# A change to a kernel

A Trainium2 kernel in raw Bass. Each change is traced through the code before it is run; then its result is given, and at the end why.

## The inputs

From the reference program:

~~~python
kernel_name = 'mk_adj_seq_d2_adj_r2_020cd6'
~~~

The reference program's inputs, by name, type and shape:

~~~text
x: float32 [64, 128, 256]
adj: int32 [64, 128, 128]
L0_gnn_ln1_g: float32 [256]
L0_gnn_ln1_b: float32 [256]
L0_gnn_ln2_g: float32 [256]
L0_gnn_ln2_b: float32 [256]
L0_gnn_wq: float32 [256, 256]
L0_gnn_bq: float32 [256]
L0_gnn_wk: float32 [256, 256]
L0_gnn_bk: float32 [256]
L0_gnn_wv: float32 [256, 256]
L0_gnn_bv: float32 [256]
L0_gnn_wo: float32 [256, 256]
L0_gnn_bo: float32 [256]
L0_gnn_w1: float32 [256, 1024]
L0_gnn_b1: float32 [1024]
L0_gnn_w2: float32 [1024, 256]
L0_gnn_b2: float32 [256]
L1_gnn_Wq: float32 [256, 256]
L1_gnn_bq: float32 [256]
L1_gnn_Wk: float32 [256, 256]
L1_gnn_bk: float32 [256]
L1_gnn_Wv: float32 [256, 256]
L1_gnn_bv: float32 [256]
L1_gnn_gamma: float32 [256]
L1_gnn_beta: float32 [256]
~~~

## The kernel

This version passes the check below. Parts that the changes do not touch are left out, as marked.

~~~python
import concourse.bass as bass
from concourse import mybir
from contextlib import ExitStack
F32 = mybir.dt.float32
F32R = mybir.dt.float32r
I32 = mybir.dt.int32
ALU = mybir.AluOpType
ACT = mybir.ActivationFunctionType
B, N, F = 64, 128, 256
H = 8
D = F // H
FF = 4 * F
G = 4
GROUPS = B // G
KH = F // 128
MC = FF // 128
GN = G * N
GF = G * F
PAIR = 2
ROUNDS = 4
SLOTS = 2 * ROUNDS
HOPS = 4
ALPHA = 0.1
# ... lines 24 to 27 left out
QSCALE = 1.0 / float(D) ** 0.5
# ... lines 29 to 35 left out
def graph_transformer(nc, x, adj, vec_cols, vec_rows, wq, wk, wv, wo, w1, w2, hwq, hwk, hwv, out):
# ... lines 37 to 39 left out
    def sb(stack, name, shape, dt=F32):
        return stack.enter_context(nc.sbuf_tensor(name, shape, dt))
    def sem(name):
        return outer.enter_context(nc.semaphore(name))
# ... lines 44 to 48 left out
    with outer:
        bank = [outer.enter_context(nc.psum_tensor(f"bank{i}", [128, 512], F32)) for i in range(8)]
        acts = sb(outer, "acts", [128, GROUPS * GF])
# ... lines 52 to 64 left out
        xn = sb(outer, "xn", [128, G, F])
        xnT = tuple(sb(outer, f"xnT_{p}", [128, KH, GN], F32R) for p in ("hi", "lo"))
        def split_weight(stack, name, shape):
            return tuple(sb(stack, f"{name}_{part}", shape, F32R) for part in ("hi", "lo"))
        wq_s = split_weight(outer, "wq", [128, KH, F])
        wk_s = split_weight(outer, "wk", [128, KH, F])
        wv_s = split_weight(outer, "wv", [128, KH, F])
# ... lines 72 to 91 left out
        m_t_ready = sem("m_t_ready")
        m_hi_ready = sem("m_hi_ready")
        m_lo_ready = sem("m_lo_ready")
        up_ready = sem("up_ready")
        down_done = sem("down_done")
# ... lines 97 to 103 stand in the diff
        tr = bank[4:6]
        def mlp_norm_stats(dve, g):
            for j in range(G):
                last = nc.vector.bn_stats(stats[:, j, :], acts[:, bass.ds(g * GF + j * F, F)])
# ... lines 108 to 126 left out
        def mlp_transpose(pe, g):
            pe.wait_ge(m_normed, g + 1)
            for half in range(KH):
# ... lines 130 to 132 left out
                last.then_inc(m_t_ready, 1)
# ... lines 134 to 139 left out
        def mlp_add_down(dve, g):
            dve.wait_ge(b2_added, g + 1)
            dve.wait_ge(down_done, g * MC + MC)
            for i in range(2):
                where = acts[:, bass.ds(g * GF + i * PAIR * F, PAIR * F)]
                nc.vector.tensor_tensor(where, bank[6 + i][:, :], where, ALU.add).then_inc(x2_added, 1)
        def mlp_split_high(act, g):
            for half in range(KH):
                act.wait_ge(m_t_ready, g * 2 + half + 1)
                nc.scalar.activation(xnT[0][:, half, :], tr[half][:, :], ACT.Copy).then_inc(m_hi_ready, 1)
        def split_low(dve, g, hi_ready, lo_ready):
            for half in range(KH):
# ... lines 152 to 157 stand in the diff
                    last = nc.tensor.transpose(lin[half][:, j * N:(j + 1) * N],
                                               xn[:, j, half * 128:(half + 1) * 128], ident[:, :])
                last.then_inc(proj_ready, 1)
            def feature_major(which, half):
# ... lines 162 to 165 left out
                last.then_inc(proj_ready, 1)
            def node_major(which, pair):
# ... lines 168 to 174 left out
                last.then_inc(proj_ready, 1)
# ... lines 176 to 187 left out
        def attention_phase():
            s = ExitStack()
            with s:
# ... lines 191 to 194 left out
                qT = [sb(s, f"qT{i}", [128, KH, GN]) for i in range(2)]
# ... lines 196 to 204 left out
                score_bank, pt_bank, lin = bank[0:2], bank[2:4], bank[4:6]
# ... lines 206 to 235 left out
                resid_ready = sem("resid_ready")
# ... lines 237 to 241 left out
                proj_ready = sem("proj_ready")
# ... lines 243 to 250 left out
                pt_copied = sem("pt_copied")
# ... lines 252 to 272 left out
                cur_units_at = {6: (0, 1), 7: (2, 3)}
                prev_units_at = {1: (4,), 2: (5,), 3: (6, 7)}
# ... lines 275 to 277 left out
                def _(sp):
                    def load(g, par):
                        sp.dma_start(xin[par][:, :, :], x[g, :, :, :]).then_inc(x_loaded[par], 16)
                        sp.dma_start(adj_sb[par][:, :, :], adj[g, :, :, :]).then_inc(adj_loaded[par], 16)
# ... lines 282 to 292 left out
                def _(pool):
# ... lines 294 to 300 left out
                    def root(g):
                        wait_apart(pool, moments_ready, g + 1, pool_waits)
                        nc.gpsimd.tensor_scalar(var_eps[:, :], moments[:, :, 1], EPS, None, ALU.add)\
                            .then_inc(var_ready, 1)
                        pool.wait_ge(var_ready, g + 1)
                        nc.gpsimd.tensor_tensor(rstd[:, :], var_eps[:, :], neg_half[:, :], ALU.pow)\
                            .then_inc(rstd_ready, 1)
                    def mask(g, par, early, step):
# ... lines 309 to 330 left out
                    def normalise_round(g, slot):
                        pair, r = slot // ROUNDS, slot % ROUNDS
                        pool.wait_ge(shares_ready, g * SLOTS + slot + 1)
                        part = probs[pair][:, :, r:H:4, :]
# ... lines 335 to 385 left out
                    def transpose_probs(g, unit, early):
                        graph, half = unit // 2, unit % 2
                        pair = graph // PAIR
                        if unit % 4 == 0:
                            pe.wait_ge(normalised, g * SLOTS + ROUNDS * pair + ROUNDS)
                        if not early:
                            pe.wait_ge(pt_copied, g * SLOTS + unit - 1)
                        for c in range(4):
                            last = nc.tensor.transpose(pt_bank[unit % 2][:, c * N:(c + 1) * N],
                                                       probs[pair][:, graph % PAIR, 4 * half + c, :], ident[:, :])
                        last.then_inc(pt_ready, 1)
# ... lines 397 to 504 left out
                def _(act):
# ... lines 506 to 513 left out
                    def project(g, par, chunk, early):
# ... lines 515 to 518 left out
                        elif chunk < 4:
# ... lines 520 to 522 left out
                            nc.scalar.activation(qT[par][:, h, :], lin[h][:, :], ACT.Identity,
                                                 scale=-QSCALE, bias=q_bias[:, h:h + 1])\
# ... lines 525 to 542 left out
                    def copy_probs(g, unit, early):
                        act.wait_ge(pt_ready, g * SLOTS + unit + 1)
                        if not early:
                            act.wait_ge(pv_ready, g * SLOTS + unit - 1)
                        nc.scalar.activation(probsT[unit % 2][:, :], pt_bank[unit % 2][:, :], ACT.Copy)\
                            .then_inc(pt_copied, 1)
# ... lines 549 to 573 left out
                def _(dve):
# ... lines 575 to 592 left out
                    def mask_round(g, par, slot, early):
# ... lines 594 to 673 left out
                    def fold_biases():
# ... lines 675 to 677 left out
                        nc.vector.tensor_tensor(q_bias[:, :], fold_bank[:, fold_at["wq"]:fold_at["wq"] + KH],
                                                cols[:, COLS["bq"]], ALU.add).then_inc(col_biases_ready, 1)
                        nc.vector.tensor_tensor(cv[:, :], fold_bank[:, fold_at["wv"]:fold_at["wv"] + KH],
                                                cols[:, COLS["bv"]], ALU.add).then_inc(cv_ready, 1)
# ... lines 682 to 703 left out
                    def group(g, par, cur, prev, nxt):
                        for slot in range(SLOTS):
# ... lines 706 to 722 left out
                            if cur and not nxt and slot == 1:
                                dve.wait_ge(proj_ready, GROUPS * 8 - 6)
# ... lines 725 to 739 left out
                            if cur and not prev and slot == 3:
                                dve.wait_ge(fold_ready, 1)
                                nc.vector.tensor_tensor(b1_folded[:, :], wo_bank[:, 0:MC], cols[:, COLS["b1"]],
                                                        ALU.add).then_inc(b1_ready, 1)
                    run(dve, group)
        def mlp_phase():
            s = ExitStack()
            with s:
# ... lines 748 to 772 left out
                def _(pool):
                    def group(g, prev, nxt):
                        pool.wait_ge(m_normed, g + 1)
                        where = group_acts(g).rearrange("p (j f) -> p j f", j=G)
                        nc.gpsimd.tensor_tensor(where, where, row("b2").unsqueeze(1).broadcast_to([128, G, F]),
                                                ALU.add).then_inc(b2_added, 1)
                        if nxt:
                            mlp_root(pool, g + 1)
# ... lines 781 to 787 stand in the diff
                        if not early:
                            pe.wait_ge(gelu_done, g * MC + m - RING + 1)
                        mlp_up(g, m)
                    def down_chunk(g, m, early):
                        pe.wait_ge(hid_split, g * MC + m + 1)
                        if m == 0 and not early:
                            pe.wait_ge(x2_added, g * 2)
# ... lines 795 to 802 left out
                    def group(g, prev, nxt):
# ... lines 804 to 807 left out
                                down_chunk(g, m - 2, early=not prev)
# ... lines 809 to 815 stand in the diff
                            down_chunk(g, m, early=False)
                    run(pe, group)
                @block.scalar
                def _(act):
                    def group(g, prev, nxt):
# ... lines 821 to 828 left out
                        else:
                            for half in range(KH):
                                act.wait_ge(h_proj_ready, half + 1)
# ... lines 832 to 835 left out
                def _(dve):
# ... lines 837 to 845 left out
                    def group(g, prev, nxt):
                        for m in range(MC):
# ... lines 848 to 853 left out
                                mlp_norm_stats(dve, g + 1)
# ... lines 855 to 864 stand in the diff
                            split_low(dve, 0, h_hi_ready, h_lo_ready)
                    def refill_weight(i):
                        hi, lo = (wq_s, wk_s, wv_s)[i]
# ... lines 868 to 873 left out
        def hop_phase():
            s = ExitStack()
            with s:
# ... lines 877 to 883 stand in the diff
                z0 = [sb(s, f"z0{i}", [128, G, F]) for i in range(2)]
                z0_part = [sb(s, f"z0_part{i}", [128, G, F]) for i in range(2)]
                resid = [sb(s, f"resid{i}", [128, G, F]) for i in range(2)]
                probs = [sb(s, f"h_probs{i}", [128, PAIR, H, N]) for i in range(2)]
                least = [sb(s, f"h_least{i}", [128, PAIR * H]) for i in range(2)]
# ... lines 889 to 896 stand in the diff
                dve_waits = sem("h_dve_waits")
# ... lines 898 to 902 left out
                resid_ready = sem("h_resid_ready")
                proj_ready, hi_ready, lo_ready = h_proj_ready, h_hi_ready, h_lo_ready
# ... lines 905 to 907 left out
                round_kept = sem("round_kept")
                round_masked = sem("h_round_masked")
                exp_done = sem("h_exp_done")
                pt_ready = sem("h_pt_ready")
# ... lines 912 to 934 stand in the diff
                    return g * 8 + (8 if par else 16)
                def run(engine, group, drain):
                    group(0, 0, cur=True, prev=False, nxt=True, tail=False)
                    group(1, 1, cur=True, prev=True, nxt=True, tail=False)
                    for i in range(1, GROUPS // 2 - 1):
                        group(i * 2, 0, cur=True, prev=True, nxt=True, tail=True)
                        group(i * 2 + 1, 1, cur=True, prev=True, nxt=True, tail=True)
                    group(GROUPS - 2, 0, cur=True, prev=True, nxt=True, tail=True)
# ... lines 943 to 952 stand in the diff
                    def load(g, par):
                        sp.dma_start(adj_sb[par][:, :, :], adj[g, :, :, :]).then_inc(adj_loaded[par], 16)
                    def store(g, pair):
                        sp.wait_ge(y_ready, g * 2 + pair + 1)
                        sp.dma_start(out[g, :, PAIR * pair:PAIR * (pair + 1), :], y[pair][:, :, :])\
                            .then_inc(y_free[pair], 16)
                    load(0, 0)
                    load(1, 1)
                    for pair in range(2):
                        sp.sem_inc(y_free[pair], 16)
                    def group(g, par, more):
                        if more:
                            sp.wait_ge(mask_ready, g + 1)
                            load(g + 2, par)
                        for pair in range(2):
                            store(g, pair)
                    for i in range(0, GROUPS // 2 - 1):
                        group(i * 2, 0, True)
                        group(i * 2 + 1, 1, True)
                    group(GROUPS - 2, 0, False)
                    group(GROUPS - 1, 1, False)
                    for pair in range(2):
                        sp.wait_ge(y_free[pair], 16 * (GROUPS + 1))
                @block.gpsimd
                def _(pool):
                    def mask(g, par, early):
                        if not early:
                            pool.wait_ge(round_masked, (g - 1) * SLOTS)
                        wait_apart(pool, adj_loaded[par], loaded(g, par), pool_waits)
                        nc.gpsimd.tensor_scalar(fill[par][:, :, :], adj_sb[par][:, :, :], 0.0, HOP_MASK,
                                                ALU.is_equal, ALU.mult).then_inc(fill_ready, 1)
                        wait_apart(pool, fill_ready, g + 1, pool_waits)
                        nc.gpsimd.tensor_scalar(keep[par][:, :, :], fill[par][:, :, :], -1.0 / HOP_MASK, 1.0,
# ... lines 986 to 999 stand in the diff
                        pair, r = slot // ROUNDS, slot % ROUNDS
                        pool.wait_ge(shares_ready, n + 1)
                        part = probs[pair][:, :, r:H:4, :]
                        nc.gpsimd.tensor_tensor(
                            part, part, shares[slot % 2][:, :, :].unsqueeze(3)
                            .broadcast_to([128, PAIR, KH, N]), ALU.mult).then_inc(normalised, 1)
                    def root(n):
                        wait_apart(pool, moments_ready, n + 1, pool_waits)
                        nc.gpsimd.tensor_scalar(var_eps[:, 0:PAIR], moments[:, 0:PAIR, 1], EPS, None, ALU.add)\
                            .then_inc(var_ready, 1)
                        pool.wait_ge(var_ready, n + 1)
                        nc.gpsimd.tensor_tensor(rstd[:, 0:PAIR], var_eps[:, 0:PAIR], neg_half[:, 0:PAIR], ALU.pow)\
                            .then_inc(rstd_ready, 1)
                    mask(0, 0, early=True)
                    def group(g, par, cur, prev, nxt, tail):
                        for slot in range(SLOTS):
                            if prev and slot == 0:
# ... lines 1017 to 1044 stand in the diff
                        elif chunk == 1:
                            if not first:
# ... lines 1047 to 1057 left out
                    def scores(g, par, slot, early):
                        if slot == 0:
                            pe.wait_ge(proj_copied, g * 4 + 4)
                        if not early:
                            pe.wait_ge(round_kept, g * SLOTS + slot)
                        score_rounds(score_bank, qT[par], kT[par], slot // ROUNDS, slot % ROUNDS)\
                            .then_inc(scores_ready, 1)
                    def transpose_probs(g, unit, early):
                        graph, half = unit // 2, unit % 2
                        pair = graph // PAIR
                        if unit % 4 == 0:
                            pe.wait_ge(normalised, g * SLOTS + ROUNDS * pair + ROUNDS)
                        if not early:
                            pe.wait_ge(pt_copied, g * SLOTS + unit - 1)
                        for c in range(4):
                            last = nc.tensor.transpose(pt_bank[unit % 2][:, c * N:(c + 1) * N],
                                                       probs[pair][:, graph % PAIR, 4 * half + c, :], ident[:, :])
                        last.then_inc(pt_ready, 1)
                    def forward_products(to, z_, pair):
# ... lines 1077 to 1086 left out
                    def back_transposes(to, zT_):
                        for j in range(PAIR):
                            for half in range(KH):
                                transpose = nc.tensor.transpose(
# ... lines 1091 to 1127 stand in the diff
                                    project(g + 1, 1 - par, chunk)
# ... lines 1129 to 1171 stand in the diff
                    def project(g, par, chunk, early):
                        act.wait_ge(proj_ready, g * 8 + chunk + 1)
                        if chunk < 2:
                            nc.scalar.activation(xsT[0][:, chunk, :], lin[chunk][:, :], ACT.Copy)\
# ... lines 1176 to 1187 left out
                    def exponentials(g, slot, early):
# ... lines 1189 to 1192 left out
                        for j in range(PAIR):
                            for half in range(KH):
                                h = r + 4 * half
                                last = nc.scalar.activation(
                                    probs[pair][:, j, h, :], probs[pair][:, j, h, :], ACT.Exp, scale=-1.0,
                                    bias=least[pair][:, j * H + h:j * H + h + 1],
                                    accum_out=sums[slot % 2][:, j, half:half + 1])
                        last.then_inc(exp_done, 1)
                    def copy_probs(g, unit, early):
# ... lines 1202 to 1259 stand in the diff
                    def values(g, par, p, early):
                        dve.wait_ge(proj_ready, g * 8 + 7 + p)
# ... lines 1262 to 1268 left out
                    def keep_round(g, par, slot, early):
# ... lines 1270 to 1275 left out
                        nc.vector.tensor_tensor(
# ... lines 1277 to 1279 left out
                            .broadcast_to([128, PAIR, KH, N]), ALU.mult).then_inc(round_kept, 1)
                    def mask_round(g, par, slot):
                        pair, r = slot // ROUNDS, slot % ROUNDS
                        wait_apart(dve, round_kept, g * SLOTS + slot + 1, dve_waits)
# ... lines 1284 to 1291 left out
                    def invert_sums(g, slot, early):
                        n = g * SLOTS + slot
                        if not early:
                            dve.wait_ge(normalised, n - 1)
# ... lines 1296 to 1320 stand in the diff
                        wait_apart(dve, stats_ready, n + 1, dve_waits)
                        for j in range(PAIR):
                            last = nc.vector.bn_aggr(moments[:, j, :], stats[:, j, :])
                        last.then_inc(moments_ready, 1)
                    def final_centre(g, pair):
                        n = g * 2 + pair
                        dve.wait_ge(rstd_ready, n + 1)
                        for j in range(PAIR):
                            last = nc.vector.scalar_tensor_tensor(
                                out=y[pair][:, j, :], in0=y[pair][:, j, :], scalar=moments[:, j, 0:1],
                                in1=row("gamma"), op0=ALU.subtract, op1=ALU.mult)
                        last.then_inc(centred, 1)
                    def final_scale(g, pair):
                        n = g * 2 + pair
                        dve.wait_ge(centred, n + 1)
                        for j in range(PAIR):
                            last = nc.vector.scalar_tensor_tensor(
                                out=y[pair][:, j, :], in0=y[pair][:, j, :], scalar=rstd[:, j:j + 1],
                                in1=row("beta"), op0=ALU.mult, op1=ALU.add)
                        last.then_inc(y_ready, 1)
# ... lines 1341 to 1413 stand in the diff
            with att_stack:
# ... lines 1415 to 1449 left out
~~~

## The check

Each version is built for the chip and then run in the instruction-level simulator with its race detector on. The run must end, and the outputs must be finite and agree with the reference within bounds. A version can fail by a data race, a semaphore race, a deadlock, NaN or inf, wrong values, a read of memory that it has not written, or a refusal by the build. The simulator fills memory that was never written with NaN and refuses most reads of bytes that still belong to an earlier tile.

## Change 1, to the kernel above

~~~diff
--- before.py
+++ after.py
@@ -97,7 +97,6 @@
         b2_added = sem("b2_added")
         x2_added = sem("x2_added")
         RING = 4
-        xs_ready = sem("xs_ready")
         h_proj_ready = sem("h_proj_ready")
         h_hi_ready = sem("xsT_hi_ready")
         h_lo_ready = sem("xsT_lo_ready")
@@ -152,6 +151,8 @@
                 dve.wait_ge(hi_ready, g * 2 + half + 1)
                 nc.vector.tensor_tensor(xnT[1][:, half, :], tr[half][:, :], f32(xnT[0][:, half, :]),
                                         ALU.subtract).then_inc(lo_ready, 1)
+        def group_x(g):
+            return acts[:, g * GF:(g + 1) * GF].rearrange("p (j f) -> p j f", j=G)
         def pe_project(pe, lin, xn, act_s, weights, proj_ready):
             def transpose(half):
                 for j in range(G):
@@ -781,7 +782,7 @@
                     run(pool, group)
                 @block.tensor
                 def _(pe):
-                    hop_transpose = pe_project(pe, tr, xn, xnT, None, h_proj_ready)[0]
+                    hop_transpose = pe_project(pe, tr, group_x(0), xnT, None, h_proj_ready)[0]
                     def up_chunk(g, m, early):
                         if m == 0:
                             pe.wait_ge(m_lo_ready, g * 2 + 2)
@@ -809,7 +810,7 @@
                         if nxt:
                             mlp_transpose(pe, g + 1)
                         else:
-                            pe.wait_ge(xs_ready, 1)
+                            pe.wait_ge(x2_added, 2)
                             for half in range(KH):
                                 hop_transpose(half)
                         for m in (MC - 2, MC - 1):
@@ -855,10 +856,6 @@
                             if nxt and m == 4:
                                 dve.wait_ge(m_t_ready, g * 2 + 2)
                                 mlp_normalise(dve, g + 1)
-                            if not nxt and m == 4:
-                                dve.wait_ge(m_t_ready, GROUPS * 2)
-                                nc.vector.tensor_copy(xn[:, :, :].rearrange("p j f -> p (j f)"), acts[:, 0:GF])\
-                                    .then_inc(xs_ready, 1)
                         if nxt:
                             split_low(dve, g + 1, m_hi_ready, m_lo_ready)
                         else:
@@ -877,7 +874,6 @@
                 adj_sb = [sb(s, f"h_adj_sb{i}", [128, G, N], I32) for i in range(2)]
                 keep = [sb(s, f"keep{i}", [128, G, N]) for i in range(2)]
                 fill = [sb(s, f"fill{i}", [128, G, N]) for i in range(2)]
-                xs = [xn, sb(s, "xs1", [128, G, F])]
                 xsT = xnT
                 qT = [sb(s, f"h_qT{i}", [128, KH, GN]) for i in range(2)]
                 kT = [sb(s, f"h_kT{i}", [128, KH, GN]) for i in range(2)]
@@ -889,8 +885,8 @@
                 sums = [sb(s, f"h_sums{i}", [128, PAIR, KH]) for i in range(2)]
                 shares = [sb(s, f"shares{i}", [128, PAIR, KH]) for i in range(2)]
                 probsT = [sb(s, f"h_probsT{i}", [128, 4, 4 * N]) for i in range(2)]
-                zT = sb(s, "zT", [128, PAIR, KH * N])
-                z = sb(s, "z", [128, PAIR, F])
+                zT = [sb(s, f"zT{i}", [128, PAIR, KH * N]) for i in range(2)]
+                z = [sb(s, f"z{i}", [128, PAIR, F]) for i in range(2)]
                 y = [sb(s, f"y{i}", [128, PAIR, F]) for i in range(2)]
                 score_bank, pt_bank, lin = bank[0:2], bank[2:4], bank[4:6]
                 fwd_bank, back_bank = bank[6], bank[7]
@@ -912,23 +908,17 @@
                 pt_copied = sem("h_pt_copied")
                 shares_ready = sem("shares_ready")
                 normalised = sem("normalised")
-                fwd_ready = sem("fwd_ready")
-                zT_copied = sem("zT_copied")
-                back_ready = sem("back_ready")
-                z_ready = sem("z_ready")
+                fwd_ready = [sem(f"fwd_ready{i}") for i in range(2)]
+                zT_copied = [sem(f"zT_copied{i}") for i in range(2)]
+                back_ready = [sem(f"back_ready{i}") for i in range(2)]
+                z_ready = [sem(f"z_ready{i}") for i in range(2)]
                 stats_ready = sem("h_stats_ready")
                 moments_ready = sem("h_moments_ready")
                 var_ready = sem("h_var_ready")
                 rstd_ready = sem("h_rstd_ready")
                 centred = sem("centred")
                 y_ready = sem("y_ready")
-                lane_zT = qT[0][:, 0, :].rearrange("p (j n) -> p j n", j=PAIR)
-                lane_z = qT[0][:, 1, :].rearrange("p (j f) -> p j f", j=PAIR)
                 lane_fwd, lane_back_bank = score_bank
-                lane_fwd_ready = sem("lane_fwd_ready")
-                lane_zT_copied = sem("lane_zT_copied")
-                lane_back_ready = sem("lane_back_ready")
-                lane_z_ready = sem("lane_z_ready")
                 last = GROUPS - 1
                 y_free = [sem(f"y_free{i}") for i in range(2)]
                 def loaded(g, par):
@@ -943,10 +933,13 @@
                     group(GROUPS - 1, 1, cur=True, prev=True, nxt=False, tail=True)
                     drain()
                 chunks_at = {1: (0, 1), 2: (2,), 3: (3,), 4: (4,), 5: (5,), 6: (6,)}
-                prev_units_at = {1: (4,), 2: (5,), 3: (6, 7)}
+                prev_units_at = {1: (4, 5), 2: (6, 7)}
                 cur_units_at = {6: (0, 1), 7: (2, 3)}
-                def hop_number(g, pair, hop):
-                    return g * 2 * HOPS + pair * HOPS + hop
+                prev_copies_at = {0: (2, 3), 2: (4, 5), 3: (6, 7)}
+                cur_copies_at = {7: (0, 1)}
+                hop_at = {0: (0, 0, 1), 1: (1, 3, 2), 2: (0, 1, 1), 3: (1, 0, 1),
+                          4: (0, 2, 1), 5: (1, 1, 1), 6: (0, 3, 1), 7: (1, 2, 1)}
+                final_at = {1: 0, 4: 1}
                 block = s.enter_context(nc.Block())
                 @block.sync
                 def _(sp):
@@ -986,14 +979,14 @@
                                                 ALU.mult, ALU.add).then_inc(mask_ready, 1)
                     def z_parts(g, par, early):
                         if not early:
-                            pool.wait_ge(z_ready, (g - 1) * 2 * HOPS)
+                            pool.wait_ge(z_ready[1], (g - 1) * HOPS)
                         wait_apart(pool, z0_ready, g * 2 + 2, pool_waits)
                         nc.gpsimd.tensor_scalar(z0_part[par][:, :, :], z0[par][:, :, :], ALPHA, None, ALU.mult)\
                             .then_inc(z0_part_ready, 1)
                     def residual(g, par):
                         pool.wait_ge(z0_part_ready, g + 1)
-                        pool.wait_ge(xs_ready, g + 1)
-                        nc.gpsimd.tensor_tensor(resid[par][:, :, :], xs[par][:, :, :], z0_part[par][:, :, :],
+                        pool.wait_ge(x2_added, g * 2 + 2)
+                        nc.gpsimd.tensor_tensor(resid[par][:, :, :], group_x(g), z0_part[par][:, :, :],
                                                 ALU.add).then_inc(resid_ready, 1)
                     def normalise_round(g, slot):
                         n = g * SLOTS + slot
@@ -1017,28 +1010,26 @@
                                 normalise_round(g - 1, SLOTS - 1)
                             if cur and slot > 0:
                                 normalise_round(g, slot - 1)
-                            if cur and slot == 1:
+                            if nxt and slot == 1:
+                                mask(g + 1, 1 - par, early=not prev)
+                            if tail and slot in final_at:
+                                root((g - 2) * 2 + final_at[slot])
+                            if slot == 4:
                                 z_parts(g, par, early=isinstance(g, int) and g < 2)
-                            if tail and slot == 2:
-                                root((g - 2) * 2 + 1)
-                            if cur and slot == 2:
+                            if slot == 5:
                                 residual(g, par)
-                            if nxt and slot == 5:
-                                mask(g + 1, 1 - par, early=not prev)
-                            if prev and slot == 5:
-                                root((g - 1) * 2)
                     def drain():
                         normalise_round(last, SLOTS - 1)
-                        for n in (last * 2 - 1, last * 2, last * 2 + 1):
+                        for n in range(last * 2 - 2, last * 2 + 2):
                             root(n)
                     run(pool, group, drain)
                 @block.tensor
                 def _(pe):
                     def project(g, par, chunk, first=False):
                         transpose, feature_major, node_major = pe_project(
-                            pe, lin, xs[par], xsT, {"q": wq_s, "k": wk_s, "v": wv_s}, proj_ready)
+                            pe, lin, group_x(g), xsT, {"q": wq_s, "k": wk_s, "v": wv_s}, proj_ready)
                         if chunk == 0:
-                            pe.wait_ge(xs_ready, g + 1)
+                            pe.wait_ge(x2_added, g * 2 + 2)
                             if not first:
                                 pe.wait_ge(z0_ready, g * 2 - 1)
                             transpose(0)
@@ -1091,37 +1082,34 @@
                                     to[:, j * F + half * 128:j * F + (half + 1) * 128],
                                     zT_[:, j, half * N:(half + 1) * N], ident[:, :])
                         return transpose
-                    def forward(g, par, pair, hop, early):
-                        n = hop_number(g, pair, hop)
+                    def forward(g, par, pair, hop, bank_free=True, to=fwd_bank):
+                        n = g * HOPS + hop
                         if hop == 0:
                             pe.wait_ge(pt_copied, g * SLOTS + 4 * pair + 4)
                             pe.wait_ge(z0_ready, g * 2 + 2)
-                            if early:
-                                pe.wait_ge(x2_added, GROUPS * 2)
-                            else:
-                                pe.wait_ge(zT_copied, n)
                         else:
-                            pe.wait_ge(z_ready, n)
-                        forward_products(fwd_bank, z if hop else z0[par][:, PAIR * pair:PAIR * (pair + 1), :],
-                                         pair).then_inc(fwd_ready, 1)
-                    def back(g, pair, hop, early):
-                        n = hop_number(g, pair, hop)
-                        pe.wait_ge(zT_copied, n + 1)
-                        if hop == 0 and not early:
-                            pe.wait_ge(z_ready, n)
-                        back_transposes(back_bank, zT).then_inc(back_ready, 1)
+                            pe.wait_ge(z_ready[pair], n)
+                        if not bank_free:
+                            pe.wait_ge(zT_copied[1 - pair], n + 2 if pair else n - 1)
+                        forward_products(to, z[pair] if hop else z0[par][:, PAIR * pair:PAIR * (pair + 1), :],
+                                         pair).then_inc(fwd_ready[pair], 1)
+                    def back(g, pair, hop, bank_free=True, to=back_bank):
+                        n = g * HOPS + hop
+                        pe.wait_ge(zT_copied[pair], n + 1)
+                        if not bank_free:
+                            pe.wait_ge(z_ready[1 - pair], n + 2 if pair else n - 1)
+                        back_transposes(to, zT[pair]).then_inc(back_ready[pair], 1)
                     for chunk in range(2, 7):
                         project(0, 0, chunk, first=True)
                     def group(g, par, cur, prev, nxt, tail):
-                        first = isinstance(g, int) and g == 1
+                        second = g == 1
                         for slot in range(SLOTS):
-                            if cur and slot % 2 == 0:
+                            if slot % 2 == 0:
                                 scores(g, par, slot, early=not prev and slot < 2)
-                            if tail and slot == 0:
-                                back(g - 2, 1, HOPS - 1, early=False)
-                            if prev and slot > 0:
-                                back(g - 1, (slot - 1) // HOPS, (slot - 1) % HOPS, early=first and slot == 1)
-                            if cur and slot == 0:
+                            pair, hop, ago = hop_at[slot - 1] if slot else (1, 2, 2)
+                            if g >= ago:
+                                back(g - ago, pair, hop, bank_free=second and pair == 0 and hop < 2)
+                            if slot == 0:
                                 project(g, par, 7)
                             if nxt:
                                 for chunk in chunks_at.get(slot, ()):
@@ -1129,43 +1117,38 @@
                             if prev:
                                 for unit in prev_units_at.get(slot, ()):
                                     transpose_probs(g - 1, unit, early=False)
-                            if cur:
-                                for unit in cur_units_at.get(slot, ()):
-                                    transpose_probs(g, unit, early=not prev and unit < 2)
-                            if prev:
-                                forward(g - 1, 1 - par, slot // HOPS, slot % HOPS, early=first and slot == 0)
-                    def lane_forward(hop):
-                        if hop == 0:
-                            pe.wait_ge(pt_copied, GROUPS * SLOTS)
-                            pe.wait_ge(round_kept, GROUPS * SLOTS)
-                        else:
-                            pe.wait_ge(lane_z_ready, hop)
-                        forward_products(lane_fwd, lane_z if hop else z0[1][:, PAIR:2 * PAIR, :], 1)\
-                            .then_inc(lane_fwd_ready, 1)
-                    def lane_back(hop):
-                        pe.wait_ge(lane_zT_copied, hop + 1)
-                        back_transposes(lane_back_bank, lane_zT).then_inc(lane_back_ready, 1)
+                            for unit in cur_units_at.get(slot, ()):
+                                transpose_probs(g, unit, early=not prev and unit < 2)
+                            pair, hop, ago = hop_at[slot]
+                            if second and slot == 0:
+                                pe.wait_ge(x2_added, GROUPS * 2)
+                            if g >= ago:
+                                forward(g - ago, (g - ago) % 2, pair, hop,
+                                        bank_free=second and pair == 0 and hop < 2)
                     def drain():
-                        back(last - 1, 1, HOPS - 1, early=False)
-                        forward(last, 1, 0, 0, early=False)
-                        back(last, 0, 0, early=False)
-                        forward(last, 1, 0, 1, early=False)
+                        back(last - 1, 1, 2, bank_free=False)
+                        forward(last, 1, 0, 0, bank_free=False)
+                        pe.wait_ge(round_kept, GROUPS * SLOTS)
+                        forward(last - 1, 0, 1, 3, to=lane_fwd)
+                        back(last, 0, 0, bank_free=False)
                         transpose_probs(last, 4, early=False)
                         transpose_probs(last, 5, early=False)
-                        back(last, 0, 1, early=False)
+                        back(last - 1, 1, 3, to=lane_back_bank)
+                        forward(last, 1, 0, 1)
                         transpose_probs(last, 6, early=False)
                         transpose_probs(last, 7, early=False)
-                        forward(last, 1, 0, 2, early=False)
-                        lane_forward(0)
-                        back(last, 0, 2, early=False)
-                        forward(last, 1, 0, 3, early=False)
-                        lane_back(0)
-                        lane_forward(1)
-                        back(last, 0, 3, early=False)
-                        lane_back(1)
+                        back(last, 0, 1)
+                        forward(last, 1, 1, 0, to=lane_fwd)
+                        pe.wait_ge(z_ready[1], last * HOPS)
                         for hop in range(2, HOPS):
-                            lane_forward(hop)
-                            lane_back(hop)
+                            forward(last, 1, 0, hop)
+                            back(last, 1, hop - 2, to=lane_back_bank)
+                            forward(last, 1, 1, hop - 1, to=lane_fwd)
+                            back(last, 0, hop)
+                        for hop in range(2, HOPS):
+                            back(last, 1, hop, to=lane_back_bank)
+                            if hop + 1 < HOPS:
+                                forward(last, 1, 1, hop + 1, to=lane_fwd)
                     run(pe, group, drain)
                 @block.scalar
                 def _(act):
@@ -1202,58 +1185,51 @@
                         pair = unit // 4
                         act.wait_ge(pt_ready, g * SLOTS + unit + 1)
                         if unit % 4 == 0 and not early:
-                            act.wait_ge(fwd_ready, (g - 1) * 2 * HOPS + (pair + 1) * HOPS)
+                            act.wait_ge(fwd_ready[pair], g * HOPS)
                         nc.scalar.activation(probsT[pair][:, unit % 4, :], pt_bank[unit % 2][:, :], ACT.Copy)\
                             .then_inc(pt_copied, 1)
-                    def copy_hop(g, pair, hop, early):
-                        n = hop_number(g, pair, hop)
-                        act.wait_ge(fwd_ready, n + 1)
-                        if not early:
-                            act.wait_ge(back_ready, n)
-                        nc.scalar.activation(zT[:, :, :].rearrange("p j n -> p (j n)"), fwd_bank[:, :], ACT.Copy,
+                    def copy_hop(g, pair, hop, of=fwd_bank):
+                        act.wait_ge(fwd_ready[pair], g * HOPS + hop + 1)
+                        nc.scalar.activation(zT[pair][:, :, :].rearrange("p j n -> p (j n)"), of[:, :], ACT.Copy,
                                              scale=1.0 - ALPHA)\
-                            .then_inc(zT_copied, 1)
+                            .then_inc(zT_copied[pair], 1)
                     for chunk in range(2, 6):
                         project(0, 0, chunk, early=True)
                     def group(g, par, cur, prev, nxt, tail):
                         for slot in range(SLOTS):
-                            if tail and slot == 0:
-                                copy_hop(g - 2, 1, HOPS - 1, early=False)
-                            if prev and slot > 0:
-                                copy_hop(g - 1, (slot - 1) // HOPS, (slot - 1) % HOPS,
-                                         early=isinstance(g, int) and g == 1 and slot == 1)
+                            if prev:
+                                for unit in prev_copies_at.get(slot, ()):
+                                    copy_probs(g - 1, unit, early=g == 1)
                             if prev and slot == 0:
                                 exponentials(g - 1, SLOTS - 1, early=False)
-                            if cur and slot > 0:
+                            pair, hop, ago = hop_at[slot - 1] if slot else (1, 2, 2)
+                            if g >= ago:
+                                copy_hop(g - ago, pair, hop)
+                            if slot > 0:
                                 exponentials(g, slot - 1, early=not prev and slot < 3)
+                            for unit in cur_copies_at.get(slot, ()):
+                                copy_probs(g, unit, early=not prev)
                             if nxt:
                                 for chunk in chunks_at.get(slot, ()):
                                     if chunk < 6:
                                         project(g + 1, 1 - par, chunk, early=not prev)
-                            if prev:
-                                for unit in prev_units_at.get(slot, ()):
-                                    copy_probs(g - 1, unit, early=isinstance(g, int) and g == 1)
-                            if cur:
-                                for unit in cur_units_at.get(slot, ()):
-                                    copy_probs(g, unit, early=not prev)
-                    def lane_copy_hop(hop):
-                        act.wait_ge(lane_fwd_ready, hop + 1)
-                        if hop:
-                            act.wait_ge(lane_back_ready, hop)
-                        nc.scalar.activation(qT[0][:, 0, :], lane_fwd[:, :], ACT.Copy, scale=1.0 - ALPHA)\
-                            .then_inc(lane_zT_copied, 1)
                     def drain():
-                        copy_hop(last - 1, 1, HOPS - 1, early=False)
+                        copy_probs(last, 2, early=False)
+                        copy_probs(last, 3, early=False)
                         exponentials(last, SLOTS - 1, early=False)
-                        copy_hop(last, 0, 0, early=False)
-                        copy_hop(last, 0, 1, early=False)
-                        for unit in range(4, 8):
-                            copy_probs(last, unit, early=False)
-                        copy_hop(last, 0, 2, early=False)
-                        lane_copy_hop(0)
-                        copy_hop(last, 0, 3, early=False)
-                        for hop in range(1, HOPS):
-                            lane_copy_hop(hop)
+                        copy_hop(last - 1, 1, 2)
+                        copy_hop(last, 0, 0)
+                        copy_hop(last - 1, 1, 3, lane_fwd)
+                        copy_probs(last, 4, early=False)
+                        copy_probs(last, 5, early=False)
+                        copy_hop(last, 0, 1)
+                        copy_probs(last, 6, early=False)
+                        copy_probs(last, 7, early=False)
+                        copy_hop(last, 1, 0, lane_fwd)
+                        for hop in range(2, HOPS):
+                            copy_hop(last, 0, hop)
+                            copy_hop(last, 1, hop - 1, lane_fwd)
+                        copy_hop(last, 1, HOPS - 1, lane_fwd)
                     run(act, group, drain)
                 @block.vector
                 def _(dve):
@@ -1296,25 +1272,22 @@
                         dve.wait_ge(exp_done, n + 1)
                         nc.vector.reciprocal(shares[slot % 2][:, :, :], sums[slot % 2][:, :, :])\
                             .then_inc(shares_ready, 1)
-                    def take_hop(g, par, pair, hop):
+                    def take_hop(g, par, pair, hop, of=back_bank):
                         last_hop = hop == HOPS - 1
                         if last_hop:
                             dve.wait_ge(resid_ready, g + 1)
                             dve.wait_ge(y_free[pair], g * 16 + 16)
                         elif hop == 0:
                             dve.wait_ge(z0_part_ready, g + 1)
-                        dve.wait_ge(back_ready, hop_number(g, pair, hop) + 1)
-                        to = y[pair] if last_hop else z
+                        dve.wait_ge(back_ready[pair], g * HOPS + hop + 1)
+                        to = y[pair] if last_hop else z[pair]
                         part = resid[par] if last_hop else z0_part[par]
-                        nc.vector.tensor_tensor(to[:, :, :], back_bank[:, :].rearrange("p (j f) -> p j f", j=PAIR),
+                        nc.vector.tensor_tensor(to[:, :, :], of[:, :].rearrange("p (j f) -> p j f", j=PAIR),
                                                 part[:, PAIR * pair:PAIR * (pair + 1), :], ALU.add)\
-                            .then_inc(z_ready, 1)
-                    def final_stats(g, pair, in_lane=False):
+                            .then_inc(z_ready[pair], 1)
+                    def final_stats(g, pair):
                         n = g * 2 + pair
-                        if in_lane:
-                            dve.wait_ge(lane_z_ready, HOPS)
-                        else:
-                            dve.wait_ge(z_ready, (n + 1) * HOPS)
+                        dve.wait_ge(z_ready[pair], g * HOPS + HOPS)
                         for j in range(PAIR):
                             last = nc.vector.bn_stats(stats[:, j, :], y[pair][:, j, :])
                         last.then_inc(stats_ready, 1)
@@ -1341,73 +1314,50 @@
                     def final_norm(g, pair):
                         final_centre(g, pair)
                         final_scale(g, pair)
-                    def copy_x(g, par, early):
-                        if not early:
-                            dve.wait_ge(resid_ready, g - 1)
-                            dve.wait_ge(proj_ready, g * 8 - 14)
-                        nc.vector.tensor_copy(xs[par][:, :, :].rearrange("p j f -> p (j f)"),
-                                              acts[:, bass.ds(g * GF, GF)]).then_inc(xs_ready, 1)
-                    copy_x(1, 1, early=True)
                     mlp_add_down(dve, GROUPS - 1)
                     values(0, 0, 0, early=True)
                     def group(g, par, cur, prev, nxt, tail):
-                        early = isinstance(g, int) and g < 2
+                        early = g < 2
                         for slot in range(SLOTS):
-                            if cur:
-                                keep_round(g, par, slot, early=not prev)
-                            if tail and slot == 0:
-                                take_hop(g - 2, par, 1, HOPS - 1)
-                            if prev and slot > 0:
-                                take_hop(g - 1, 1 - par, (slot - 1) // HOPS, (slot - 1) % HOPS)
-                            if cur:
-                                mask_round(g, par, slot)
-                            if nxt and prev and slot == 0:
-                                copy_x(g + 1, 1 - par, early=early)
-                            if tail and slot == 2:
-                                final_stats(g - 2, 1)
-                            if tail and slot == 3:
-                                final_centre(g - 2, 1)
-                            if tail and slot == 4:
-                                final_scale(g - 2, 1)
-                            if prev and slot == 5:
-                                final_stats(g - 1, 0)
-                            if prev and slot == 7:
-                                final_norm(g - 1, 0)
+                            keep_round(g, par, slot, early=not prev)
+                            pair, hop, ago = hop_at[slot - 1] if slot else (1, 2, 2)
+                            if g >= ago:
+                                take_hop(g - ago, (g - ago) % 2, pair, hop)
+                            mask_round(g, par, slot)
+                            if tail and slot in final_at:
+                                final_stats(g - 2, final_at[slot])
+                            if tail and slot - 1 in final_at:
+                                final_centre(g - 2, final_at[slot - 1])
+                            if tail and slot - 2 in final_at:
+                                final_scale(g - 2, final_at[slot - 2])
                             if prev and slot == 0:
                                 invert_sums(g - 1, SLOTS - 1, early=False)
-                            if cur and slot > 0:
+                            if slot > 0:
                                 invert_sums(g, slot - 1, early=not prev and slot < 3)
-                            if cur and slot == 0:
+                            if slot == 0:
                                 values(g, par, 1, early=early)
                             if nxt and slot == 1:
                                 split_low(dve, g + 1, hi_ready, lo_ready)
                             if nxt and slot == 6:
                                 values(g + 1, 1 - par, 0, early=early)
-                    def lane_take_hop(hop):
-                        last_hop = hop == HOPS - 1
-                        if last_hop:
-                            dve.wait_ge(y_free[1], last * 16 + 16)
-                        dve.wait_ge(lane_back_ready, hop + 1)
-                        part = resid[1] if last_hop else z0_part[1]
-                        nc.vector.tensor_tensor(y[1][:, :, :] if last_hop else lane_z,
-                                                lane_back_bank[:, :].rearrange("p (j f) -> p j f", j=PAIR),
-                                                part[:, PAIR:2 * PAIR, :], ALU.add).then_inc(lane_z_ready, 1)
                     def drain():
-                        take_hop(last - 1, 0, 1, HOPS - 1)
                         invert_sums(last, SLOTS - 1, early=False)
+                        take_hop(last - 1, 0, 1, 2)
+                        final_stats(last - 1, 0)
                         take_hop(last, 1, 0, 0)
+                        final_norm(last - 1, 0)
+                        take_hop(last - 1, 0, 1, 3, lane_back_bank)
                         final_stats(last - 1, 1)
                         take_hop(last, 1, 0, 1)
                         final_norm(last - 1, 1)
-                        take_hop(last, 1, 0, 2)
-                        lane_take_hop(0)
-                        take_hop(last, 1, 0, 3)
-                        lane_take_hop(1)
+                        for hop in range(2, HOPS):
+                            take_hop(last, 1, 1, hop - 2, lane_back_bank)
+                            take_hop(last, 1, 0, hop)
+                        take_hop(last, 1, 1, 2, lane_back_bank)
                         final_stats(last, 0)
-                        lane_take_hop(2)
                         final_norm(last, 0)
-                        lane_take_hop(3)
-                        final_stats(last, 1, in_lane=True)
+                        take_hop(last, 1, 1, 3, lane_back_bank)
+                        final_stats(last, 1)
                         final_norm(last, 1)
                     run(dve, group, drain)
         with mlp_stack:
~~~

### Trace

1. The hunks in order.
- `xs_ready` goes, and `group_x(g)` becomes a view of `acts`.
- The MLP's last `hop_transpose` reads `group_x(0)` and waits `x2_added >= 2`. The DVE copy into `xn` goes.
- `xs1` goes. `zT`, `z`, `fwd_ready`, `zT_copied`, `back_ready` and `z_ready` become one per pair. The lane names go.
- New schedule tables: `hop_at`, `final_at`, the copy tables.
- Pool: `z_parts` moves to slot 4, `residual` to 5, `mask(g + 1)` from 5 to 1. The roots go to slots 1 and 4, both for `g - 2`.
- PE, ACT and DVE: hops alternate between the pairs, and the drains are rewritten. No hunk alters the body of the sync engine.

2. Space: `xs1` is 4*256*4 = 4096 bytes per partition. The second `zT` is 2*256*4 = 2048 and the second `z` is 2048. The net growth is zero.

3. Who frees `tr` before `hop_transpose`, now that `xs_ready` is gone? In the last MLP group, `up_chunk` at m = 0 does `pe.wait_ge(m_lo_ready, g * 2 + 2)`, after the DVE's last `split_low`, which itself waited on the ACT reads. PE runs that wait before the transpose. The data of `acts` for group 0 is final at `x2_added` = 2, since `mlp_add_down` increments twice per group. `group_x` returns a three-dimensional view, as the removed `lane_zT` was, and indexing it by `[:, j, ...]` is the same form. Closed.

4. Could `fwd_bank` be overwritten before its copy? `hop_at` gives pair 0 hops 0, 1, 2, 3 at slots 0, 2, 4, 6, and pair 1 hops 0, 1, 2 at 3, 5, 7, with hop 3 at slot 1 of the next group. For pair 1 the wait is `zT_copied[0] >= n + 2`. With k = 3, hop 0, n = 12, it asks 14, which is pair 0's hop 1 (12 + 2), the forward just before. For pair 0, hop 0, n = 12, it asks `zT_copied[1] >= 11`, which is hop 2 of group 2 (8 + 3). Hop 1 asks 12, hop 3 of group 2. `back` uses the same arithmetic on `z_ready`. At `g == 1` the skipped waits would ask -1 and 0. Closed by the counts.

5. `zT[pair]` has lost its `back_ready` wait. Is it still safe? `copy_hop` waits `fwd_ready[pair]` at n + 1. For hop > 0 that forward waited `z_ready[pair] >= n`, which followed `back_ready`. For hop 0, PE issued the previous `back` first, and the Trainium skill (the TensorE page) states that matmuls start and complete in program order. Closed.

6. Banks 6 and 7 still hold the last MLP down result. `if second and slot == 0: pe.wait_ge(x2_added, GROUPS * 2)` precedes the first forward, and no `back` runs earlier because `g >= ago` fails for (1, 2, 2) at g = 1. Closed.

7. `copy_probs` for pair 0, unit 0, of group g sits at ACT slot 7 and waits `fwd_ready[0] >= g * HOPS`. `forward(g - 1, 0, 3)` runs at PE slot 6. Pair 1, unit 4 of g - 1, at slot 2 waits `fwd_ready[1] >= (g - 1) * 4`, given at PE slot 1. No cycle there.

8. `z_parts(g)` waits `z_ready[1] >= (g - 1) * HOPS`. For g = 2 this is 4, pair 1's hop 3 of group 0, taken at DVE slot 2 of group 2. Pool slot 4 can wait for that, provided Pool reaches slot 4.

9. Can Pool reach it? The moved line is `if nxt and slot == 1: mask(g + 1, 1 - par, early=not prev)`, which stands before `root((g - 2) * 2 + final_at[slot])` in the same slot. `mask` does `wait_apart(pool, adj_loaded[par], loaded(g, par), pool_waits)`. In group 0 it calls `mask(1, 1)`, where `loaded` is 8 + 8 = 16: `load(1, 1)` gives it at the start. In group 1 it calls `mask(2, 0)`, where `loaded` is 16 + 16 = 32, the second load on parity 0. Sync `group(0, 0, True)` waits `mask_ready >= 1` and issues `load(2, 0)`. Met.

10. In group 2 Pool calls `mask(3, 1)`, where `loaded` is 24 + 8 = 32, the second load on parity 1. That is `load(3, 1)`, which stands in sync `group(1, 1, True)`. Sync executes `group(0, ...)` to its end first: `load(2, 0)`, then `store(0, 0)` with `sp.wait_ge(y_ready, 1)`, then `store(0, 1)` with `sp.wait_ge(y_ready, 2)`. Only afterwards comes `load(3, 1)`. Who gives `y_ready` = 1?

11. `y_ready` comes from `final_scale(g, pair)`. On the DVE the finals are under `if tail and slot in final_at`, with `g - 2`. So `final_stats(0, 0)` stands in group 2, slot 1, `final_centre(0, 0)` in slot 2 and `final_scale(0, 0)` in slot 3. `final_centre` waits `rstd_ready >= 1`, which `root(0)` gives. `root(0)` is in Pool group 2, slot 1, after `mask(3, 1)` in Pool's program. No earlier call can supply it: the first two groups have `tail=False`, and the old `root((g - 1) * 2)` is removed.

12. Could a different order on Pool or sync save it? Each engine's waits stand in its own instruction stream, so Pool does not pass the mask's wait and sync does not pass the wait of `store(0, 0)`. The cycle is: Pool `mask(3, 1)` waits for `load(3, 1)`; sync's `load(3, 1)` waits behind `store(0, 0)`; that waits for `final_scale(0, 0)`; that waits behind `final_centre(0, 0)` for `root(0)`; `root(0)` is behind `mask(3, 1)`.

13. Check against the old schedule, to see whether the reading of the counts is right. There `root(0)` ran in Pool group 1, slot 5, and `root(1)` in group 2, slot 2, with `final_scale(0, 1)` at DVE slot 4. Both stores of group 0 could proceed, sync issued `load(3, 1)`, and `mask(3, 1)` at Pool slot 5 was met. The same counts give no cycle before and a closed one now.

14. Other places: in the new order DVE finals use n = 0, 1, 2, ... in sequence, matching `root` and `y_ready`. `moments` is rewritten at slot 4 after slot 3's `final_scale`. The bodies of `values` and `keep_round` are partly left out, so their waits cannot be checked. No printed line shows an earlier race or unwritten read in groups 0 and 1.

15. Weighing: the buffer, bank and hop counts traced close. The early mask against the sync engine's load-after-store order is a cycle on every schedule, first met in group 2. Forecast: the simulator stops with Pool, sync and DVE waiting on each other, a deadlock.

Verdict before the run: it deadlocks (chance of passing: 3 in 100).

### Result

The version deadlocked.

~~~text
DeadlockException: Deadlock detected!
simulate(): machine quiescent with 39 timeline(s) still parked — deadlock:
  core 0 I-10094: parked on SemWait { wait: SyncWait { sync_type: semaphore, id: 189, ant_name: Some("round_kept"), wait_mode: sem_ge_imm, wait_value: Some(20), wait_reg: None }, receive_overhead_ns: 29 }
  core 0 I-15043: parked on SemWait { wait: SyncWait { sync_type: semaphore, id: 190, ant_name: Some("h_round_masked"), wait_mode: sem_ge_imm, wait_value: Some(20), wait_reg: None }, receive_overhead_ns: 4 }
  core 0 I-16624: parked on SemWait { wait: SyncWait { sync_type: semaphore, id: 207, ant_name: Some("h_rstd_ready"), wait_mode: sem_ge_imm, wait_value: Some(1), wait_reg: None }, receive_overhead_ns: 7 }
[cut]
~~~

## Trying a fix

Steps 9 to 12 found this fault. `h_rstd_ready` 1 is `final_centre(0, 0)` in DVE group 2, slot 2; `round_kept` 20 is PE's `scores` for group 2, slot 4; `h_round_masked` 20 likely belongs to ACT's `exponentials(2, 3)`. A repair must put the mask behind both roots.

~~~diff
--- before.py
+++ after.py
@@ -1011,6 +1011,4 @@
                             if cur and slot > 0:
                                 normalise_round(g, slot - 1)
-                            if nxt and slot == 1:
-                                mask(g + 1, 1 - par, early=not prev)
                             if tail and slot in final_at:
                                 root((g - 2) * 2 + final_at[slot])
@@ -1019,4 +1017,6 @@
                             if slot == 5:
                                 residual(g, par)
+                            if nxt and slot == 5:
+                                mask(g + 1, 1 - par, early=not prev)
                     def drain():
                         normalise_round(last, SLOTS - 1)
~~~

At Pool slot 5 both roots of g - 2 are issued, so both stores can proceed and sync reaches the load. Pool then waits for `final_scale(g - 2, 1)` at DVE slot 6; before it, `invert_sums(g, 4)` needs only `normalised` g * 8 + 3, already given. No buffer or count changes. The risks are a left-out wait before that point, or a race in later groups or the drains that the deadlock hid; the printed hop counts close. Chance of passing: 85 in 100.

The patched version passed the check.

The pass confirms that the mask at Pool slot 5, behind `root` at slots 1 and 4, cures the deadlock; it was not run on a chip. It gives up the early mask, one part of the change. "must put the mask behind both roots" is too strong: issuing the sync engine's `load(3, 1)`, and likewise each later load, ahead of the older stores would also break this cycle. The forecast's "needs only" leaves out `dve.wait_ge(exp_done, n + 1)`. Reading the `h_round_masked` wait as ACT's guessed at left-out lines.

## Why change 1 failed

The deciding rule comes from the code: each engine meets its own waits in program order, so a load that stands behind a store inherits everything that the store waits for. Before the change both roots of group 0 stood ahead of `mask(3, 1)` in Pool's program, which kept that order safe. A chip would hang too, since the same semaphore waits form the cycle; not run.

The trace in hindsight. The forecast before the first run was right, and steps 9 to 12 decided it. One remark in step 1 is too broad: `lane_fwd` and `lane_back_bank` stay and the new drain uses them; only the other lane buffers, semaphores and functions go. It bears on nothing in the forecast. Step 14 rested partly on the left-out bodies of `values` and `keep_round`, and said so. The pass of the patched version bears out, in the simulator, the bank, hop and buffer counts of steps 4 to 8.

To carry over. When a change moves a load-dependent wait earlier on one engine, or delays the work that lets stores finish, walk the DMA-issuing engine's own order of loads and stores with the first group numbers and look for a load queued behind a store that needs the delayed work.
